# A change to a kernel

A Trainium2 kernel in raw Bass. Each change is traced through the code before it is run; then its result is given, and at the end why.

## The inputs

The reference program's inputs, by name, type and shape:

~~~text
x: float32 [12500, 256]
src: int32 [200000]
dst: int32 [200000]
L0_gnn_W: float32 [256, 512]
L0_gnn_b: float32 [256]
L0_ffn_router_w: float32 [8, 256]
L0_ffn_w1: float32 [8, 256, 256]
L0_ffn_b1: float32 [8, 256]
L0_ffn_w2: float32 [8, 256, 256]
L0_ffn_b2: float32 [8, 256]
~~~

## The kernel

This version passes the check below. Parts that the changes do not touch are left out, as marked.

~~~python
import concourse.bass as bass
from concourse import mybir
from concourse.alu_op_type import AluOpType as ALU
from contextlib import ExitStack
P = 128
N = 12500
D = 256
E = 8
EDGES = 200000
T = (N + P - 1) // P
TAIL = N - (T - 1) * P
NP = T * P
CH = 125
NCH = EDGES // CH
GC = 32
NG = NCH // GC
BITS = 7
EXP0 = 16
POW0 = 4 * 6
GA = 6
H1, H2 = 4, 25
TP = H1 * H2
assert TP >= T
KEY = 16384
B = 7
NB = T // B
XT = 256
RB = 14
R = 1 << RB
assert R >= NP + XT
NT = (2 * NP + E * (XT - 1)) // XT + 1
DUMMY = NT - 2 * NP // XT
ROWS = E * R + DUMMY * XT
SCALE = 64.0
EPS = 1e-5
class Count:
    def __init__(self, eng, sem):
        self.eng, self.sem, self.base, self.n = eng, sem, 0, 0
    def start(self, base):
        self.base, self.n = base, 0
    def done(self, instruction):
        instruction.then_inc(self.sem, 1)
        self.n += 1
    def settle(self):
        self.eng.wait_ge(self.sem, self.base + self.n)
def gnn_moe(nc, x, src_cols, edge_rows, wg, bg, rw, w1, b1, w2, b2, out):
    f32, f16, bf16, i32, u16, u8 = (mybir.dt.float32, mybir.dt.float16, mybir.dt.bfloat16, mybir.dt.int32, mybir.dt.uint16,
                               mybir.dt.uint8)
    ACT = mybir.ActivationFunctionType
    AX = mybir.AxisListType
    ds = bass.ds
    SIZE = {f32: 4, i32: 4, f16: 2, bf16: 2, u16: 2}
    agg_rows = nc.dram_tensor("agg_rows", [NP + P, D], f32).ap()
    tok_rows = nc.dram_tensor("tok_rows", [ROWS, 2 * D], f16).ap()
    y_rows = nc.dram_tensor("y_rows", [NT * XT, D], f32).ap()
    ctx = ExitStack()
    with ctx:
        def sb(name, shape, dt):
            return ctx.enter_context(nc.sbuf_tensor(name, shape, dt))
        def sem(name):
            return ctx.enter_context(nc.semaphore(name))
        xs = sb("xs", [P, T, D], f32)
        w1s = sb("w1s", [P, 2, E, 2, D], f16)
        w2s = sb("w2s", [P, 2, E, 2, D], f16)
        wgs = sb("wgs", [P, 2, 2, 2 * D], f16)
        rws = sb("rws", [P, 2, E], f32)
# ... lines 67 to 108 left out
            def __init__(self):
                self.at = 0
            def take(self, shape, dt):
                n = SIZE[dt]
                for s in shape[1:]:
                    n *= s
                a = arena[0:shape[0], self.at:self.at + n].bitcast(dt)
                self.at += (n + 31) // 32 * 32
                assert self.at <= arena_bytes, self.at
                names = "abcd"[:len(shape) - 1]
                if len(names) > 1:
                    a = a.rearrange(f"p ({' '.join(names)}) -> p {' '.join(names)}",
                                    **{k: s for k, s in zip(names, shape[1:])})
                return a
# ... lines 123 to 140 left out
        xl = one.take([P, 2, D], f16)
        pb = one.take([P, 2, D], f32)
        sf = one.take([P, 2, D], f32)
        wst = one.take([P, 2, D], f32)
        onesh = one.take([P, P], f16)
        brow = one.take([P, D], f16)
        bpart = xn[0:1, :, :].rearrange("p a d -> p (a d)").bitcast(f16)[:, 0:3 * D].rearrange("p (n d) -> p n d", d=D)
        brest = pb[0:1, 0, :]
        two = Arena()
        er = two.take([P, 2, B, 2 * CH], i32)
# ... lines 151 to 169 left out
        r7 = three.take([P, 8, B], f32)
        sidx = three.take([P, 2, 2, B], i32)
        pidx = three.take([P, 2, B], i32)
        four = Arena()
        xd = four.take([P, 2, 2, 2 * D], f16)
        xT = four.take([P, 2, 2, 2, XT], f16)
        h32 = four.take([P, 2, 2, XT], f32)
        hh = four.take([P, 2, 2, XT], f16)
        hl = four.take([P, 2, 2, XT], f16)
        yb = four.take([P, 2, 2, D], f32)
        four.at = (max(three.at, four.at) + 31) // 32 * 32
        tge = four.take([P, NT, E], f32)
        which = four.take([P, 2 * T], i32)
        whichf = four.take([P, 2 * T], f32)
        chosen = four.take([P, 2 * T, E], f32)
        b2s = four.take([P, E, D], f32)
        five = Arena()
        yg = five.take([P, 2, 2, B, D], f32)
        bank = [ctx.enter_context(nc.psum_tensor(f"bank{i}", [P, 512], f32)) for i in range(8)]
        s_src, s_small, s_wg = sem("s_src"), sem("s_small"), sem("s_wg")
        s_x = [sem(f"s_x{i}") for i in range(NB // 2)]
        s_wst = sem("s_wst")
        w_prep = sem("w_prep")
        zeroed, iota_ready, consts_ready = sem("zeroed"), sem("iota_ready"), sem("consts_ready")
        pool_done, vec_done = sem("pool_done"), sem("vec_done")
        passed, turn = sem("passed"), sem("turn")
        std_ready, ln_ready, var_ready = sem("std_ready"), sem("ln_ready"), sem("var_ready")
        onehots_ready, onehots_used, last_ready, last_taken = (sem("onehots_ready"), sem("onehots_used"),
                                                               sem("last_ready"), sem("last_taken"))
        xn_ready, xt_ready, xh_ready, xl_ready = sem("xn_ready"), sem("xt_ready"), sem("xh_ready"), sem("xl_ready")
        g_ready, self_added, agg_copied, self_copied = (sem("g_ready"), sem("self_added"), sem("agg_copied"),
                                                        sem("self_copied"))
        brow_zeroed, bparts_ready, s_brows, s_b2 = sem("brow_zeroed"), sem("bparts_ready"), sem("s_brows"), sem("s_b2")
        agg_stored = [sem("agg_stored0"), sem("agg_stored1")]
        s_brow = sem("s_brow")
        cid_ready, scaled, x32_ready = sem("cid_ready"), sem("scaled"), sem("x32_ready")
        er_full = [sem("er_full0"), sem("er_full1")]
        gat_ready = sem("gat_ready")
        consts3_ready = sem("consts3_ready")
        pidx_ready = sem("pidx_ready")
        pg_full = [sem("pg_full0"), sem("pg_full1")]
        pg_used = sem("pg_used")
        t_ready, tt_ready, ttc_ready, lg_ready = sem("t_ready"), sem("tt_ready"), sem("ttc_ready"), sem("lg_ready")
# ... lines 213 to 229 left out
        def tokens(a, t, n):
            return a[ds(t * P, n * P), :].rearrange("(s p) d -> p s d", p=P)
        @block.sync
        def _(sp):
            sp.dma_start(srcs, src_cols).then_inc(s_src, 16)
            sp.dma_start(bgs[:, :], bg.rearrange("(a d) -> a d", a=1).broadcast_to([P, D])).then_inc(s_small, 16)
            sp.dma_start(wgf, wg).then_inc(s_wg, 16)
            for c in range(len(s_x)):
                n = x_chunk if c < len(s_x) - 1 else x_chunk - 1
                sp.dma_start(xs[:, c * x_chunk:c * x_chunk + n, :], tokens(x, c * x_chunk, n)).then_inc(s_x[c], 16)
            sp.wait_ge(zeroed, 1)
            sp.dma_start(xs[0:TAIL, T - 1, :], x[(T - 1) * P:N, :]).then_inc(s_x[-1], 16)
            sp.dma_start(rws[:, :, :].rearrange("p a e -> p (a e)"), rw).then_inc(s_small, 16)
            sp.dma_start(b1s[:, :, :].rearrange("p a e -> p (a e)"), b1).then_inc(s_small, 16)
            sp.wait_ge(s_small, 48)
            sp.dma_start(agg_rows[NP:NP + P, :], bgs[:, :]).then_inc(s_brow, 16)
            sp.wait_ge(zt_ready, 1)
            for j in range(DUMMY):
                sp.dma_start(tok_rows[E * R + j * XT:E * R + (j + 1) * XT, :].rearrange("(h p) d -> p h d", p=P),
                             zt[:, :, :]).then_inc(dummies_stored, 16)
            sp.wait_ge(brow_zeroed, 1)
            sp.wait_ge(bparts_ready, 1)
            for n in range(3):
                sp.dma_start(brow[n:n + 1, :], bpart[:, n, :]).then_inc(s_brows, 16)
            def load_weight(w, e, u, k):
                if u >= 1:
                    sp.wait_ge(w_prep, u)
                sp.dma_start(wst, w[e, :, :].rearrange("(c k) f -> k c f", k=P)).then_inc(s_wst, 16)
            def store_agg(i):
                for k in range(2):
                    sp.wait_ge(agg_copied, 2 * i + k + 1)
                    sp.dma_start(agg_rows[ds((2 * i + k) * P, P), :], pb[:, k, :]).then_inc(agg_stored[k], 16)
            for u in range(2 * E):
                load_weight(w1 if u < E else w2, u % E, u, u % 2)
                store_agg(u)
            with sp.Fori(2 * E, T // 2) as i:
                store_agg(i)
            sp.wait_ge(zrow_ready, 1)
            sp.dma_start(b2s.rearrange("p a e -> p (a e)"),
                         b2.rearrange("e d -> (e d)").rearrange("(a n) -> a n", a=1).broadcast_to([P, E * D])
                         ).then_inc(s_b2, 16)
            sp.wait_ge(dummies_stored, 16 * DUMMY)
            for k in range(2):
                sp.wait_ge(scattered[k], 16 * 2 * B * (NB // 2))
            for e in range(E):
                row = sp.value_load(zrow[0:1, e:e + 1], min_val=0, max_val=E * R - XT)
                sp.dma_start(tok_rows[ds(row, XT), :].rearrange("(h p) d -> p h d", p=P),
                             zt[:, :, :]).then_inc(zeros_stored, 16)
            sp.wait_ge(zeros_stored, 16 * E)
            sp.wait_ge(tab_ready, 1)
            def load_tile(j, k):
                row = sp.value_load(tab[0:1, 1, ds(j, 1)], min_val=0, max_val=ROWS - XT)
                sp.dma_start(xd[:, k, :, :],
                             tok_rows[ds(row, XT), :].rearrange("(h p) d -> p h d", p=P)).then_inc(xd_full[k], 16)
            def store_tile(j, k):
                sp.wait_ge(y_taken, j + 1)
                sp.dma_start(y_rows[ds(j * XT, XT), :].rearrange("(h p) d -> p h d", p=P),
                             yb[:, k, :, :]).then_inc(y_stored[k], 16)
            for j in range(2):
                load_tile(j, j)
            for j in range(2):
                sp.wait_ge(xt4_ready, j + 1)
                load_tile(j + 2, j)
            with sp.Fori(0, NT // 2 - 2) as i:
                for k in range(2):
                    sp.wait_ge(xt4_ready, 2 * i + k + 3)
# ... lines 296 to 299 left out
            for k in range(2):
                sp.wait_ge(y_stored[k], 16 * (NT // 2))
            sp.sem_inc(experts_done, 1)
            with sp.Fori(0, NB - 1) as b:
                sp.wait_ge(out_ready, b + 1)
                sp.dma_start(tokens(out, b * B, B), xs[:, ds(b * B, B), :]).then_inc(s_out, 16)
# ... lines 306 to 310 left out
        def _(pool):
            did = Count(pool, pool_done)
            gp = nc.gpsimd
            gp.iota(iota, [[1, P], [0, 2]], 0, 0, allow_small_or_imprecise_dtypes=True).then_inc(iota_ready, 1)
            gp.memset(brow, 0.0).then_inc(brow_zeroed, 1)
            for j in range(GC):
                gp.memset(weigh[:, j // 2, :, j % 2], 2.0 ** (BITS * j + EXP0 - 127)).then_inc(iota_ready, 1)
            gp.memset(zt[:, :, :], 0.0).then_inc(zt_ready, 1)
            gp.memset(onesh, 1.0).then_inc(consts_ready, 1)
            did.done(gp.iota(pow2[:, :].bitcast(f32), [[1, NG]], POW0 // 4, 0, allow_small_or_imprecise_dtypes=True))
            gp.memset(xs[:, T - 1, :], 0.0).then_inc(zeroed, 1)
            gp.memset(one8[:, :], 1.0).then_inc(consts_ready, 1)
            gp.memset(zcol[:, :], 0.0).then_inc(consts_ready, 1)
            gp.memset(eps[:, :], EPS).then_inc(iota_ready, 1)
            gp.iota(nid[:, :], [[P, T]], 0, 1, allow_small_or_imprecise_dtypes=True).then_inc(consts_ready, 1)
            did.done(gp.memset(ident[:, :], 0.0))
            did.done(gp.memset(identh[:, :], 0.0))
            did.settle()
            gp.tensor_scalar(pow2[:, :], pow2[:, :].bitcast(f32), float(4 << 23), None, ALU.mult).then_inc(consts_ready, 1)
            for m in (ident, identh):
                gp.affine_select(out=m[:, :], in_=m[:, :], compare_op=ALU.not_equal, fill=1.0, base=0,
                                 pattern=[[-1, P]], channel_multiplier=1).then_inc(consts_ready, 1)
            def prepare_weight(ws, e, u, k):
                pool.wait_ge(s_wst, 16 * (u + 1))
                did.done(gp.tensor_scalar(wst, wst, SCALE, None, ALU.mult))
                did.settle()
                did.done(gp.tensor_copy(ws[:, 0, e, :, :], wst))
                did.settle()
                gp.tensor_tensor(ws[:, 1, e, :, :], wst, ws[:, 0, e, :, :], ALU.subtract).then_inc(w_prep, 1)
            def low_tokens(i, first):
                for k in range(2):
                    pool.wait_ge(x32_ready, 2 * i + k + 1)
                    if not first:
                        pool.wait_ge(g_ready, 2 * i + k - 1)
                    gp.tensor_tensor(xl[:, k, :], x32[:, k, :], xh[:, k, :], ALU.subtract).then_inc(xl_ready, 1)
            def add_self(i):
                for k in range(2):
                    pool.wait_ge(self_copied, 2 * i + k + 1)
                    xt_ = xs[:, ds(2 * i + k, 1), :].rearrange("p a d -> p (a d)")
                    gp.tensor_tensor(xt_, xt_, sf[:, k, :], ALU.add).then_inc(self_added, 1)
            gp.iota(kcode, [[KEY, CH]], KEY, 0, allow_small_or_imprecise_dtypes=True).then_inc(consts3_ready, 1)
            did.done(gp.memset(tri, 1.0))
            gp.memset(ones, 1.0).then_inc(consts3_ready, 1)
            gp.memset(msk, 0.0).then_inc(consts3_ready, 1)
            gp.memset(zero8, 0.0).then_inc(consts3_ready, 1)
            gp.iota(rank, [[-1, E]], E, 0, allow_small_or_imprecise_dtypes=True).then_inc(consts3_ready, 1)
            gp.iota(eoff, [[R, E]], 0, 0, allow_small_or_imprecise_dtypes=True).then_inc(consts3_ready, 1)
            did.settle()
            gp.affine_select(out=tri, in_=tri, compare_op=ALU.is_gt, fill=0.0, base=0,
                             pattern=[[1, P]], channel_multiplier=-1).then_inc(consts3_ready, 1)
            pool.wait_ge(s_small, 48)
            low_tokens(0, True)
            for u in range(2 * E):
                add_self(u)
                low_tokens(u + 1, False)
                prepare_weight(w1s if u < E else w2s, u % E, u, u % 2)
            with pool.Fori(2 * E, T // 2 - 1) as i:
                add_self(i)
                low_tokens(i + 1, False)
            add_self(T // 2 - 1)
            pool.wait_ge(cid_ready, 1)
            def gather_edges(b, k):
                pool.wait_ge(cid_ready, b + 2)
                pool.sem_inc(turn, 1)
                for s in range(B):
                    gp.indirect_dma_start(er[:, k, s, :], None, edge_rows,
                                          bass.IndirectOffsetOnAxis(cst[:, k, s:s + 1], 0)).then_inc(er_full[k], 16)
            with pool.Fori(0, NB // 2) as i:
                for k in range(2):
                    gather_edges(2 * i + k, k)
            pool.wait_ge(gat_ready, 1)
            for k in range(2):
                pool.wait_ge(agg_stored[k], 16 * (T // 2))
            pool.wait_ge(s_brow, 16)
            def gather_agg(b, k):
                pool.wait_ge(pidx_ready, b + 1)
                pool.sem_inc(turn, 1)
                for s in range(B):
                    gp.indirect_dma_start(pg[:, k, s, :], None, agg_rows,
                                          bass.IndirectOffsetOnAxis(pidx[:, k, s:s + 1], 0)).then_inc(pg_full[k], 16)
            def scatter_tokens(b, k):
                pool.wait_ge(sidx_ready, b + 1)
                pool.sem_inc(turn, 1)
                for s in range(B):
                    for r in range(2):
                        gp.indirect_dma_start(tok_rows, bass.IndirectOffsetOnAxis(sidx[:, k, r, s:s + 1], 0),
                                              thl[:, k, s, :], None).then_inc(scattered[k], 16)
            gather_agg(0, 0)
            with pool.Fori(0, NB // 2 - 1) as i:
                gather_agg(2 * i + 1, 1)
                scatter_tokens(2 * i, 0)
# ... lines 402 to 405 left out
            scatter_tokens(NB - 1, 1)
            pool.wait_ge(experts_done, 1)
            def gather_results(b, k):
                pool.wait_ge(yidx_ready, b + 1)
                pool.sem_inc(turn, 1)
                for s in range(B):
                    for r in range(2):
                        gp.indirect_dma_start(yg[:, k, r, s, :], None, y_rows,
                                              bass.IndirectOffsetOnAxis(yidx[:, k, r, s:s + 1], 0)
                                              ).then_inc(yg_full[k], 16)
            with pool.Fori(0, NB // 2) as i:
                for k in range(2):
                    gather_results(2 * i + k, k)
        @block.scalar
        def _(act):
            sc = nc.scalar
            act.wait_ge(var_ready, 1)
            act.wait_ge(iota_ready, 2 + GC)
            sc.activation(rstd[:, :], mv[:, :, 1], ACT.Sqrt, bias=eps[:, :]).then_inc(std_ready, 1)
            act.wait_ge(ln_ready, 1)
            act.wait_ge(s_brows, 48)
            def normalise(i):
                for k in range(2):
                    t = 2 * i + k
                    sc.activation(xn[:, k, :], xs[:, ds(t, 1), :].rearrange("p a d -> p (a d)"), ACT.Identity,
                                  bias=nmr[:, ds(t, 1)], scale=rstd[:, ds(t, 1)]).then_inc(xn_ready, 1)
            def take_transposed(i, first):
                for k in range(2):
                    act.wait_ge(xt_ready, 2 * i + k + 1)
                    sc.activation(xh[:, k, :], bank[k][:, 0:D], ACT.Copy).then_inc(xh_ready, 1)
                    if not first:
                        act.wait_ge(xl_ready, 2 * i + k - 1)
                    sc.activation(x32[:, k, :], bank[k][:, 0:D], ACT.Copy).then_inc(x32_ready, 1)
            def take_products(i, first):
                for k in range(2):
                    act.wait_ge(g_ready, 2 * i + k + 1)
                    if not first:
                        act.wait_ge(agg_stored[k], 16 * i)
                    sc.activation(pb[:, k, :], bank[5 + k][:, 0:D], ACT.Copy,
                                  scale=1.0 / SCALE).then_inc(agg_copied, 1)
                    if not first:
                        act.wait_ge(self_added, 2 * i + k - 1)
                    sc.activation(sf[:, k, :], bank[2 + k][:, 0:D], ACT.Copy,
                                  scale=1.0 / SCALE).then_inc(self_copied, 1)
            def scale_group(g):
                act.wait_ge(last_taken, g + 1)
                v = vbuf[:, ds(g, 1), :].rearrange("p a t -> p (a t)")
                sc.activation(v.bitcast(bf16), v, ACT.Copy, scale=pow2[:, ds(g, 1)].bitcast(f32)).then_inc(scaled, 1)
            def pair_step(i, first):
                normalise(i + 1)
                take_products(i, first)
                take_transposed(i + 1, False)
                scale_group(i)
            normalise(0)
            take_transposed(0, True)
            pair_step(0, True)
            with act.Fori(1, T // 2 - 1) as i:
                pair_step(i, False)
            take_products(T // 2 - 1, False)
            for g in range(T // 2 - 1, NG):
                scale_group(g)
            def token_batch(b, k):
                act.wait_ge(var_ready, b + 2)
                sc.activation(rstd[:, ds(b * B, B)], mv[:, ds(b * B, B), 1], ACT.Sqrt,
                              bias=eps[:, :]).then_inc(std_ready, 1)
                act.wait_ge(ln_ready, b + 2)
                for s in range(B):
                    t = b * B + s
                    sc.activation(t32[:, s, :], xs[:, ds(t, 1), :].rearrange("p a d -> p (a d)"), ACT.Identity,
                                  bias=nmr[:, ds(t, 1)], scale=rstd[:, ds(t, 1)]).then_inc(t_ready, 1)
                for s in range(B):
                    act.wait_ge(tt_ready, b * B + s + 1)
                    sc.activation(tT[:, s % 2, :], bank[s % 2][:, 0:D], ACT.Copy).then_inc(ttc_ready, 1)
                act.wait_ge(ldiff_ready, b + 1)
                sc.activation(lex, lg, ACT.Exp).then_inc(lexp_ready, 1)
            with act.Fori(0, NB // 2) as i:
                for k in range(2):
                    token_batch(2 * i + k, k)
            act.wait_ge(tab_ready, 1)
            def take_tokens(j, k, first):
                act.wait_ge(xt4_ready, j + 1)
                if not first:
                    act.wait_ge(h_ready, j - 1)
                sc.activation(xT[:, k, 0, :, :].rearrange("p a b -> p (a b)"),
                              bank[k][:, :].bitcast(f16)[:, 0:2 * XT], ACT.Copy).then_inc(xt4_hi, 1)
            def hidden(j, k, first):
                e = act.value_load(tab[0:1, 0, ds(j, 1)], min_val=0, max_val=E - 1)
                act.wait_ge(h_ready, j + 1)
                if not first:
                    act.wait_ge(hl_ready, j - 1)
                for c in range(2):
                    last = sc.activation(h32[:, k, c, :], bank[2 + k][:, c * XT:(c + 1) * XT], ACT.Gelu,
                                         bias=b1s[:, ds(e, 1), c], scale=1.0 / SCALE)
                last.then_inc(gelu_ready, 1)
            def step_of_two(i, first):
                for k in range(2):
                    take_tokens(2 * i + k + 2, k, False)
                    hidden(2 * i + k + 1, 1 - k, first and k == 0)
# ... lines 504 to 506 left out
            step_of_two(0, True)
            with act.Fori(1, NT // 2 - 1) as i:
                step_of_two(i, False)
            hidden(NT - 1, 1, False)
        @block.tensor
        def _(pe):
            mm = nc.tensor.matmul
            pe.wait_ge(consts_ready, 7)
            def group_of_chunks(g, k, first):
                pe.wait_ge(onehots_ready, g + 1)
                if not first:
                    pe.wait_ge(last_taken, g)
                for c in range(GC):
                    last = mm(bank[4][:, 0:TP], oh_lo[:, k, c // 2, :, c % 2], oh_hi[:, c // 2, :, c % 2],
                              start=(c == 0), stop=(c == GC - 1))
                last.then_inc(onehots_used, 1)
            def node_linear(i, k, first):
                pe.wait_ge(xh_ready, 2 * i + k + 1)
                pe.wait_ge(xl_ready, 2 * i + k + 1)
                if not first:
                    pe.wait_ge(self_copied, 2 * i + k - 1)
                    pe.wait_ge(agg_copied, 2 * i + k - 1)
                n = 0
                for c in range(2):
                    for a, w in ((xh, 0), (xh, 1), (xl, 0)):
                        for to, half in ((bank[2 + k], 0), (bank[5 + k], 1)):
                            mm(to[:, 0:D], a[:, k, c * P:(c + 1) * P], wgs[:, w, c, half * D:(half + 1) * D],
                               start=(n == 0), stop=(n == 5 and half == 0))
                        n += 1
                mm(bank[5 + k][:, 0:D], onesh, brow, start=False, stop=True).then_inc(g_ready, 1)
            def node_transposes(i, first):
                for k in range(2):
                    pe.wait_ge(xn_ready, 2 * i + k + 1)
                    if not first:
                        pe.wait_ge(x32_ready, 2 * i + k - 1)
                    for c in range(2):
                        last = nc.tensor.transpose(bank[k][:, c * P:(c + 1) * P], xn[:, k, c * P:(c + 1) * P],
                                                   ident[:, :])
                    last.then_inc(xt_ready, 1)
            def pair_step(i, first):
                node_transposes(i + 1, False)
                node_linear(i, 0, first)
                node_linear(i, 1, first)
# ... lines 550 to 552 left out
            node_transposes(0, True)
            pair_step(0, True)
            group_of_chunks(GA, 0, False)
            pair_step(1, False)
            group_of_chunks(GA + 1, 1, False)
            with pe.Fori(1, (NG - GA) // 2) as i:
                for u in range(2):
                    pair_step(2 * i + u, False)
                    group_of_chunks(2 * i + GA + u, u, False)
            with pe.Fori(NG - GA, T // 2 - 1) as i:
                pair_step(i, False)
            node_linear(T // 2 - 1, 0, False)
            node_linear(T // 2 - 1, 1, False)
            pe.wait_ge(consts3_ready, 7)
            def token_batch(b, k, first):
                for s in range(B + 1):
                    if s < B:
                        pe.wait_ge(t_ready, b * B + s + 1)
                        if not (first and s < 2):
                            pe.wait_ge(ttc_ready, b * B + s - 1)
                        for c in range(2):
                            last = nc.tensor.transpose(bank[s % 2][:, c * P:(c + 1) * P],
                                                       t32[:, s, c * P:(c + 1) * P], ident[:, :])
                        last.then_inc(tt_ready, 1)
                    if s >= 1:
                        q = s - 1
                        pe.wait_ge(ttc_ready, b * B + q + 1)
                        for c in range(2):
                            last = mm(bank[2][:, q * E:(q + 1) * E], tT[:, q % 2, c * P:(c + 1) * P], rws[:, c, :],
                                      start=(c == 0), stop=(c == 1))
                last.then_inc(lg_ready, 1)
                pe.wait_ge(msk_ready, b + 1)
                places = bank[3][:, 0:(B + 1) * E]
                mm(places, tri, msk.rearrange("p a e -> p (a e)"), start=True, stop=False)
                for s in range(B):
                    n = B - s
                    last = mm(bank[3][:, (s + 1) * E:(B + 1) * E].rearrange("p (a e) -> p a e", e=E), ones,
                              msk[:, s:s + 1, :].broadcast_to([P, n, E]), start=False, stop=(s == B - 1))
                last.then_inc(pos_ready, 1)
            token_batch(0, 0, True)
            token_batch(1, 1, False)
            with pe.Fori(1, NB // 2) as i:
                for k in range(2):
                    token_batch(2 * i + k, k, False)
            pe.wait_ge(tab_ready, 1)
            pe.wait_ge(w_prep, 2 * E)
            def tile_in(i, k, j, first):
                pe.wait_ge(xd_full[k], 16 * i + 16)
                if not first:
                    pe.wait_ge(xt4_hi, j - 1)
                    pe.wait_ge(xt4_lo, j - 1)
                for w in range(2):
                    flip = bank[k + 6 * w][:, :].bitcast(f16)
                    for c in range(2):
                        for h in range(2):
                            at = c * XT + h * P
                            last = nc.tensor.transpose(flip[:, at:at + P],
                                                       xd[:, k, h, w * D + c * P:w * D + (c + 1) * P], identh[:, :])
                last.then_inc(xt4_ready, 1)
            def expert_of(j):
                return pe.value_load(tab[0:1, 0, ds(j, 1)], min_val=0, max_val=E - 1)
            def tile_hidden(j, k, e, first):
                pe.wait_ge(xt4_hi, j + 1)
                pe.wait_ge(xt4_lo, j + 1)
                if not first:
                    pe.wait_ge(gelu_ready, j - 1)
                for f in range(2):
                    n = 0
                    for c in range(2):
                        for w, a in ((0, 0), (0, 1), (1, 0)):
                            last = mm(bank[2 + k][:, f * XT:(f + 1) * XT],
                                      w1s[:, w, ds(e, 1), c, f * P:(f + 1) * P].rearrange("p a f -> p (a f)"),
                                      xT[:, k, a, c, :], start=(n == 0), stop=(n == 5))
                            n += 1
                last.then_inc(h_ready, 1)
            def tile_out(j, k, e, first):
                pe.wait_ge(hh_ready, j + 1)
                pe.wait_ge(hl_ready, j + 1)
                if not first:
                    pe.wait_ge(y_taken, j - 1)
                n = 0
                for c in range(2):
                    for a, w in ((hh, 0), (hl, 0), (hh, 1)):
                        for h in range(2):
                            last = mm(bank[4 + k][:, h * D:(h + 1) * D], a[:, k, c, h * P:(h + 1) * P],
                                      w2s[:, w, ds(e, 1), c, :].rearrange("p a d -> p (a d)"),
                                      start=(n == 0 and h == 0), stop=(n == 5 and h == 1))
                        n += 1
                last.then_inc(y_ready, 1)
            def step_of_two(i, first):
                e = [expert_of(2 * i), expert_of(2 * i + 1), expert_of(2 * i + 2)]
                for k in range(2):
                    j = 2 * i + k
                    tile_in(i + 1, k, j + 2, False)
                    tile_hidden(j + 1, 1 - k, e[k + 1], first and k == 0)
                    tile_out(j, k, e[k], first)
# ... lines 649 to 651 left out
            step_of_two(0, True)
            with pe.Fori(1, NT // 2 - 1) as i:
                step_of_two(i, False)
            e = [expert_of(NT - 2), expert_of(NT - 1)]
# ... lines 656 to 659 left out
        def _(dve):
            ve = nc.vector
            did = Count(dve, vec_done)
            def step(instruction):
                did.done(instruction)
                did.settle()
            dve.wait_ge(s_src, 16)
            step(ve.tensor_scalar(part, srcs, P - 1, None, ALU.bitwise_and))
            step(ve.tensor_copy(lo7, part))
            step(ve.tensor_scalar(srcs, srcs, 7, None, ALU.logical_shift_right))
            step(ve.tensor_scalar(part, srcs, 41.0, None, ALU.mult))
            step(ve.tensor_scalar(part, part, 10, None, ALU.logical_shift_right))
            did.done(ve.tensor_copy(hi1, part))
            did.done(ve.scalar_tensor_tensor(hi2, part, -float(H2), srcs, ALU.mult, ALU.add))
            dve.wait_ge(s_small, 48)
            step(ve.tensor_scalar(brest, bgs[0:1, :], SCALE, None, ALU.mult))
            for n in range(3):
                step(ve.tensor_copy(bpart[:, n, :], brest))
                if n < 2:
                    step(ve.tensor_tensor(brest, brest, bpart[:, n, :], ALU.subtract))
            dve.sem_inc(bparts_ready, 1)
            dve.wait_ge(s_wg, 16)
            did.done(ve.tensor_scalar(wgf, wgf, SCALE, None, ALU.mult))
            did.settle()
            did.done(ve.tensor_copy(wgs[:, 0, :, :].rearrange("p a b -> p (a b)"), wgf))
            did.settle()
            did.done(ve.tensor_tensor(wgs[:, 1, :, :].rearrange("p a b -> p (a b)"), wgf,
                                      wgs[:, 0, :, :].rearrange("p a b -> p (a b)"), ALU.subtract))
            before = did.n
            def layer_statistics(b):
                for s in range(B):
                    did.done(ve.bn_stats(bst3[:, s, :], xs[:, ds(b * B + s, 1), :].rearrange("p a d -> p (a d)")))
                did.settle()
                dve.sem_inc(passed, 1)
                for s in range(B):
                    did.done(ve.bn_aggr(mvb[:, s, :], bst3[:, s, :]))
                did.settle()
                did.done(ve.tensor_copy(mv[:, ds(b * B, B), :], mvb[:, :, :]))
            dve.wait_ge(iota_ready, 2 + GC)
            dve.wait_ge(consts_ready, 7)
            def pairs(table, g):
                return table[:, ds(g * GC, GC)].rearrange("p (c q) -> p c q", q=2).unsqueeze(2)
            def low_onehots(g, k, first):
                if not first:
                    dve.wait_ge(onehots_used, g - 1)
                ve.tensor_tensor(oh_lo[:, k, :, :, :], iota[0:CH, :, :].unsqueeze(1).broadcast_to([CH, GC // 2, P, 2]),
                                 pairs(lo7, g).broadcast_to([CH, GC // 2, P, 2]), ALU.is_equal)
            def high_onehots(g, first):
                if not first:
                    dve.wait_ge(onehots_ready, g)
                did.done(ve.tensor_tensor(oh_1, iota[0:CH, 0:H1, :].unsqueeze(1).broadcast_to([CH, GC // 2, H1, 2]),
# ... lines 711 to 713 left out
                did.settle()
                did.done(ve.tensor_tensor(oh_1, oh_1, weigh, ALU.mult))
                did.settle()
                if not first:
                    dve.wait_ge(onehots_used, g)
                for a in range(H1):
                    last = ve.tensor_tensor(oh_hi[:, :, a * H2:(a + 1) * H2, :], oh_2,
                                            oh_1[:, :, a:a + 1, :].broadcast_to([CH, GC // 2, H2, 2]), ALU.mult)
                last.then_inc(onehots_ready, 1)
            def take_group(g):
                dve.wait_ge(onehots_used, g + 1)
                sums = bank[4][:, 0:T].bitcast(u16).rearrange("p (t h) -> p t h", h=2)
                ve.tensor_scalar(vbuf[:, ds(g, 1), :].rearrange("p a t -> p (a t)"), sums[:, :, 1], 7, None,
                                  ALU.logical_shift_right).then_inc(last_taken, 1)
            def group(g, k, first, base):
                did.start(base)
                low_onehots(g, k, isinstance(g, int) and g < 2)
                if not first:
                    take_group(g - 1)
                high_onehots(g, first)
            per = 2 * B + 1
            for c in range(len(s_x)):
                if c < GA:
                    group(c, c % 2, c == 0, before)
                    before += 3
                dve.wait_ge(s_x[c], 16 if c < len(s_x) - 1 else 32)
                for k in range(2):
                    did.start(before)
                    layer_statistics(2 * c + k)
                    before += per
            did.settle()
            dve.sem_inc(var_ready, 1)
            dve.wait_ge(std_ready, 1)
            did.done(ve.reciprocal(rstd[:, :], rstd[:, :]))
            did.settle()
            ve.scalar_tensor_tensor(nmr[:, :], mv[:, :, 0], -1.0, rstd[:, :], ALU.mult, ALU.mult).then_inc(ln_ready, 1)
            before += 1
            with dve.Fori(GA // 2, NG // 2) as i:
# ... lines 752 to 769 left out
            def give_chunks(b, k):
                ve.tensor_copy(cst[:, k, :], cid[:, ds(b * B, B)]).then_inc(cid_ready, 1)
            def edge_batch(b, k, i, ahead):
                dve.wait_ge(er_full[k], 16 * B * i + 16 * B)
                did.done(ve.tensor_tensor(ekey, er[:, k, :, CH:2 * CH],
# ... lines 775 to 803 left out
            def give_rows(b, k):
                did.done(ve.tensor_copy(pidx[:, k, :], gat[:, ds(b * B, B)]))
                did.settle()
                dve.sem_inc(pidx_ready, 1)
            def token_batch(b, k, i, first, ahead):
                def bc(a):
                    return a.unsqueeze(2).broadcast_to([P, B, E])
# ... lines 811 to 823 left out
                step(ve.reciprocal(rb, rb))
                ve.scalar_tensor_tensor(nb, mv[:, ds(b * B, B), 0], -1.0, rb, ALU.mult, ALU.mult).then_inc(ln_ready, 1)
                dve.wait_ge(t_ready, b * B + B)
                if not first:
# ... lines 828 to 844 left out
                def pick(top, hot):
                    step(ve.tensor_reduce(top, pr, AX.X, ALU.max))
                    step(ve.tensor_tensor(tmp, pr, bc(top), ALU.is_equal))
                    step(ve.tensor_tensor(tmp, tmp, rk, ALU.mult))
                    step(ve.tensor_reduce(q, tmp, AX.X, ALU.max))
                    step(ve.tensor_tensor(hot, rk, bc(q), ALU.is_equal))
# ... lines 851 to 922 left out
            def take_tokens(j, k, first):
                dve.wait_ge(xt4_ready, j + 1)
                if not first:
                    dve.wait_ge(h_ready, j - 1)
                ve.tensor_copy(xT[:, k, 1, :, :].rearrange("p a b -> p (a b)"),
                               bank[6 + k][:, :].bitcast(f16)[:, 0:2 * XT]).then_inc(xt4_lo, 1)
            def split_hidden(j, k, first):
                dve.wait_ge(gelu_ready, j + 1)
                if not first:
                    dve.wait_ge(y_ready, j - 1)
                ve.tensor_copy(hh[:, k, :, :], h32[:, k, :, :]).then_inc(hh_ready, 1)
                dve.wait_ge(hh_ready, j + 1)
                ve.tensor_tensor(hl[:, k, :, :], h32[:, k, :, :], hh[:, k, :, :], ALU.subtract).then_inc(hl_ready, 1)
            def take_results(i, j, k, first):
                e = dve.value_load(tab[0:1, 0, ds(j, 1)], min_val=0, max_val=E - 1)
                dve.wait_ge(y_ready, j + 1)
                if not first:
                    dve.wait_ge(y_stored[k], 16 * i)
                bias = b2s[:, ds(e, 1), :].broadcast_to([P, 2, D])
                ve.scalar_tensor_tensor(yb[:, k, :, :], bank[4 + k][:, :].rearrange("p (h d) -> p h d", h=2),
                                        1.0 / SCALE, bias, ALU.mult, ALU.add).then_inc(y_taken, 1)
            def step_of_two(i, first):
                for k in range(2):
                    j = 2 * i + k
                    take_tokens(j + 2, k, False)
                    split_hidden(j + 1, 1 - k, first and k == 0)
                    take_results(i, j, k, first)
# ... lines 950 to 958 left out
            take_results(NT // 2 - 1, NT - 1, 1, False)
            def give_slots(b, k, base):
                did.start(base)
                did.done(ve.tensor_copy(yidx[:, k, :, :], slots[:, :, ds(b * B, B)]))
                did.settle()
                dve.sem_inc(yidx_ready, 1)
            def result_batch(b, k, i, ahead, base):
                did.start(base)
                dve.wait_ge(yg_full[k], 16 * 2 * B * i + 16 * 2 * B)
# ... lines 968 to 985 left out
def kernel(x, src, dst, L0_gnn_W, L0_gnn_b, L0_ffn_router_w, L0_ffn_w1, L0_ffn_b1, L0_ffn_w2, L0_ffn_b2):
# ... lines 987 to 1006 left out
    args = [nc.dram_tensor(k, v.shape, mb.dt.from_np(v.dtype), kind="ExternalInput").ap() for k, v in arrays.items()]
    out = nc.dram_tensor("out", (N, D), mb.dt.float32, kind="ExternalOutput").ap()
# ... lines 1009 to 1011 left out
~~~

## The check

Each version is built for the chip and then run in the instruction-level simulator with its race detector on. The run must end, and the outputs must be finite and agree with the reference within bounds. A version can fail by a data race, a semaphore race, a deadlock, NaN or inf, wrong values, a read of memory that it has not written, or a refusal by the build. The simulator fills memory that was never written with NaN and refuses most reads of bytes that still belong to an earlier tile.

## Change 1, to the kernel above

~~~diff
--- before.py
+++ after.py
@@ -251,18 +251,28 @@
             sp.wait_ge(bparts_ready, 1)
             for n in range(3):
                 sp.dma_start(brow[n:n + 1, :], bpart[:, n, :]).then_inc(s_brows, 16)
-            def load_weight(w, e, u, k):
-                if u >= 1:
-                    sp.wait_ge(w_prep, u)
-                sp.dma_start(wst, w[e, :, :].rearrange("(c k) f -> k c f", k=P)).then_inc(s_wst, 16)
+            def load_weight(w, e, c):
+                sp.dma_start(wst[:, c, :], w[ds(e, 1), c * P:(c + 1) * P, :].rearrange("e k f -> k (e f)")
+                             ).then_inc(s_wst, 16)
             def store_agg(i):
                 for k in range(2):
                     sp.wait_ge(agg_copied, 2 * i + k + 1)
                     sp.dma_start(agg_rows[ds((2 * i + k) * P, P), :], pb[:, k, :]).then_inc(agg_stored[k], 16)
-            for u in range(2 * E):
-                load_weight(w1 if u < E else w2, u % E, u, u % 2)
-                store_agg(u)
-            with sp.Fori(2 * E, T // 2) as i:
+            def store_and_load(i, c, w, e):
+                store_agg(i)
+                sp.wait_ge(w_prep, i + 1)
+                load_weight(w, e, c)
+            for c in range(2):
+                load_weight(w1, 0, c)
+            with sp.Fori(0, E - 1) as e:
+                for c in range(2):
+                    store_and_load(2 * e + c, c, w1, e + 1)
+            for c in range(2):
+                store_and_load(2 * E - 2 + c, c, w2, 0)
+            with sp.Fori(0, E - 1) as e:
+                for c in range(2):
+                    store_and_load(2 * E + 2 * e + c, c, w2, e + 1)
+            with sp.Fori(4 * E - 2, T // 2) as i:
                 store_agg(i)
             sp.wait_ge(zrow_ready, 1)
             sp.dma_start(b2s.rearrange("p a e -> p (a e)"),
@@ -330,13 +340,16 @@
             for m in (ident, identh):
                 gp.affine_select(out=m[:, :], in_=m[:, :], compare_op=ALU.not_equal, fill=1.0, base=0,
                                  pattern=[[-1, P]], channel_multiplier=1).then_inc(consts_ready, 1)
-            def prepare_weight(ws, e, u, k):
-                pool.wait_ge(s_wst, 16 * (u + 1))
-                did.done(gp.tensor_scalar(wst, wst, SCALE, None, ALU.mult))
-                did.settle()
-                did.done(gp.tensor_copy(ws[:, 0, e, :, :], wst))
-                did.settle()
-                gp.tensor_tensor(ws[:, 1, e, :, :], wst, ws[:, 0, e, :, :], ALU.subtract).then_inc(w_prep, 1)
+            def prepare_weight(ws, e, u, c, base):
+                did.start(base)
+                pool.wait_ge(s_wst, 16 * u + 16)
+                pool.sem_inc(turn, 1)
+                did.done(gp.tensor_scalar(wst[:, c, :], wst[:, c, :], SCALE, None, ALU.mult))
+                did.settle()
+                high, low = (ws[:, n, ds(e, 1), c, :].rearrange("p e f -> p (e f)") for n in range(2))
+                did.done(gp.tensor_copy(high, wst[:, c, :]))
+                did.settle()
+                gp.tensor_tensor(low, wst[:, c, :], high, ALU.subtract).then_inc(w_prep, 1)
             def low_tokens(i, first):
                 for k in range(2):
                     pool.wait_ge(x32_ready, 2 * i + k + 1)
@@ -360,11 +373,15 @@
                              pattern=[[1, P]], channel_multiplier=-1).then_inc(consts3_ready, 1)
             pool.wait_ge(s_small, 48)
             low_tokens(0, True)
-            for u in range(2 * E):
-                add_self(u)
-                low_tokens(u + 1, False)
-                prepare_weight(w1s if u < E else w2s, u % E, u, u % 2)
-            with pool.Fori(2 * E, T // 2 - 1) as i:
+            before_w = did.n
+            for n, ws in ((0, w1s), (2 * E, w2s)):
+                with pool.Fori(0, E) as e:
+                    for c in range(2):
+                        u = 2 * e + (n + c)
+                        add_self(u)
+                        low_tokens(u + 1, False)
+                        prepare_weight(ws, e, u, c, before_w + 2 * u)
+            with pool.Fori(4 * E, T // 2 - 1) as i:
                 add_self(i)
                 low_tokens(i + 1, False)
             add_self(T // 2 - 1)
@@ -436,32 +453,35 @@
                     if not first:
                         act.wait_ge(xl_ready, 2 * i + k - 1)
                     sc.activation(x32[:, k, :], bank[k][:, 0:D], ACT.Copy).then_inc(x32_ready, 1)
-            def take_products(i, first):
-                for k in range(2):
-                    act.wait_ge(g_ready, 2 * i + k + 1)
-                    if not first:
-                        act.wait_ge(agg_stored[k], 16 * i)
-                    sc.activation(pb[:, k, :], bank[5 + k][:, 0:D], ACT.Copy,
-                                  scale=1.0 / SCALE).then_inc(agg_copied, 1)
-                    if not first:
-                        act.wait_ge(self_added, 2 * i + k - 1)
-                    sc.activation(sf[:, k, :], bank[2 + k][:, 0:D], ACT.Copy,
-                                  scale=1.0 / SCALE).then_inc(self_copied, 1)
+            def take_products(i, k, first):
+                act.wait_ge(g_ready, 2 * i + k + 1)
+                if not first:
+                    act.wait_ge(agg_stored[k], 16 * i)
+                sc.activation(pb[:, k, :], bank[5 + k][:, 0:D], ACT.Copy, scale=1.0 / SCALE).then_inc(agg_copied, 1)
+                if not first:
+                    act.wait_ge(self_added, 2 * i + k - 1)
+                sc.activation(sf[:, k, :], bank[2 + k][:, 0:D], ACT.Copy, scale=1.0 / SCALE).then_inc(self_copied, 1)
             def scale_group(g):
                 act.wait_ge(last_taken, g + 1)
                 v = vbuf[:, ds(g, 1), :].rearrange("p a t -> p (a t)")
                 sc.activation(v.bitcast(bf16), v, ACT.Copy, scale=pow2[:, ds(g, 1)].bitcast(f32)).then_inc(scaled, 1)
-            def pair_step(i, first):
-                normalise(i + 1)
-                take_products(i, first)
+            def pair_step(i, first, ahead):
+                take_products(i, 0, first)
+                if ahead:
+                    act.wait_ge(xt_ready, 2 * i + 4)
+                    normalise(i + 2)
+                take_products(i, 1, first)
                 take_transposed(i + 1, False)
                 scale_group(i)
             normalise(0)
             take_transposed(0, True)
-            pair_step(0, True)
-            with act.Fori(1, T // 2 - 1) as i:
-                pair_step(i, False)
-            take_products(T // 2 - 1, False)
+            normalise(1)
+            pair_step(0, True, True)
+            with act.Fori(1, T // 2 - 2) as i:
+                pair_step(i, False, True)
+            pair_step(T // 2 - 2, False, False)
+            take_products(T // 2 - 1, 0, False)
+            take_products(T // 2 - 1, 1, False)
             for g in range(T // 2 - 1, NG):
                 scale_group(g)
             def token_batch(b, k):
@@ -595,7 +615,7 @@
                 for k in range(2):
                     token_batch(2 * i + k, k, False)
             pe.wait_ge(tab_ready, 1)
-            pe.wait_ge(w_prep, 2 * E)
+            pe.wait_ge(w_prep, 4 * E)
             def tile_in(i, k, j, first):
                 pe.wait_ge(xd_full[k], 16 * i + 16)
                 if not first:
~~~

### Trace

1. The diff, hunk by hunk.
 - SP: `load_weight(w, e, c)` now moves half `c` of an expert's matrix into `wst[:, c, :]` and adds 16 to `s_wst`. `store_and_load` pairs `store_agg(i)` with a wait on `w_prep`. The static loop becomes `Fori` loops.
 - Pool: `prepare_weight` works on one half, with `did.start(base)`, a wait `16 * u + 16` on `s_wst` and `sem_inc(turn, 1)`.
 - Pool loop: two `Fori(0, E)` loops give u = 0..31, then `Fori(4 * E, T // 2 - 1)`.
 - ACT: `take_products` is split by k, and `normalise(i + 2)` moves between the halves behind a wait on `xt_ready`. It touches `xn`, `pb`, `sf` and banks 2, 3, 5, 6.
 - PE: the wait on `w_prep` goes from 16 to 32.

2. Counts on SP. T = 98, so T // 2 = 49; E = 8. Two loads go ahead of any store. The first `Fori(0, 7)` gives i = 0..13 with `w1` experts 1..7. The static pair gives i = 14, 15 with `w2` expert 0. The second `Fori` gives i = 16..29 with `w2` experts 1..7. The last loop runs i = 30..48. That is 49 stores and 2 + 14 + 2 + 14 = 32 loads. On Pool u runs 0..15, then 16..31, then 32..47, then `add_self(48)`. Each `prepare_weight` raises `w_prep` once, 32 in all, which matches `pe.wait_ge(w_prep, 4 * E)`.

3. Does each half hold the right data? Load number u has c = u % 2 and is the half of rows `c * P:(c + 1) * P` of expert u // 2 within its matrix. Pool writes `ws[:, n, ds(e, 1), c, :]` with the same c and e, for u = 17: `w2s`, e = 0, c = 1; the SP load for it came from i = 15, `w2`, 0, c = 1. The DRAM view `[1, 128, 256]` rearranged to `[128, 256]` has the shape of `wst[:, c, :]`. Values and shapes agree.

4. The Pool counter. Before the loop `did.done` ran for the `pow2` iota, two identity memsets and `tri`: `before_w` = 4. Each `prepare_weight` calls `done` twice, so unit u starts from 4 + 2u; its settles wait for 5 + 2u and 6 + 2u. For u = 31 those are 67 and 68, and the running total reaches 68. Counts are exact.

5. Reuse of a `wst` half. Load u + 2 overwrites half u % 2, and `store_and_load(u, ...)` waits `w_prep` >= u + 1. The increment rides on the last reader of that half, `gp.tensor_tensor(low, wst[:, c, :], high, ALU.subtract)`. `w_prep` is raised in unit order, and u + 1 is reached only when unit u is done, since unit u + 1 waits on its own later work after its `settle`. The overwrite is ordered.

6. The fill side of the same buffer. Are the two loads told apart by the Pool wait? The start is
 `for c in range(2): load_weight(w1, 0, c)`
with no wait between the two, so halves 0 and 1 are in flight together, both adding to the single `s_wst`. Pool unit 0 then runs `pool.wait_ge(s_wst, 16)`. The old code had one load at a time, because load u waited for `w_prep` >= u, so 16(u + 1) could only mean that load u had landed.
 Here the increments of load 1 can count toward 16 before load 0 has finished. The Trainium skill's DMA page says that a DMA's 16 comes as separate increments from engines that finish independently, and that with two DMAs in flight on one semaphore the wait can pass before the first has fully landed. Issue from the same SP queue does not help: the same page says completion is not FIFO per issuing engine. With 14 from load 0 and 2 from load 1, the wait is met while part of `wst[:, 0, :]` is still to be written.

7. Does some other wait order load 0 before load 1's increments? SP reaches load 1 immediately after load 0; between the two stands nothing. In the steady state, load u + 2 is issued after `w_prep` >= u + 1, while load u + 1 may still be in flight, since unit u waited only for 16u + 16. So unit u + 1's wait of 16(u + 1) + 16 can be met in part by load u + 2. The ambiguity is present at the start by construction and on later trips as well. The other double buffers here use one semaphore per slot (`agg_stored[k]`, `er_full[k]`, `xd_full[k]`), and shared ones such as `s_small` and `s_brows` are waited on at their full totals, 48. `s_wst` at 16 of 32 outstanding is neither.

8. ACT's `xn` reuse. `normalise(1)` follows `take_transposed(0, True)`, which waited for `xt_ready` 1 and 2, so the transposes of pair 0 have read `xn`. In `pair_step(i)` the wait is `xt_ready` >= 2i + 4, raised by `node_transposes(i + 1)`, the last readers of `xn` for pair i + 1. For i = 46: 96; pairs 0..47 give 96. The last `normalise` is then pair 48, and `pair_step(47, False, False)` adds none. Pair count 49 is covered.

9. Could the moved wait hang? PE's `pair_step(i)` issues `node_transposes(i + 1)` first, needing `xn_ready` 2i + 3 and 2i + 4 (given in ACT's previous step) and `x32_ready` 2i + 1 and 2i + 2 (given by `take_transposed(i)`, also previous). So `xt_ready` 2i + 4 does not depend on ACT's present step. `take_products(i, 1)` needs `self_added` 2i, from Pool's `add_self(i - 1)`. Pool unit i - 1 waits for load i - 1, issued by SP after store i - 3. SP's `store_agg(i)` precedes its wait on `w_prep`, so `agg_stored` for ACT's next trip is not held behind it. No cycle appears.

10. `normalise(i + 2)` reads `xs` tiles 2i + 4 and 2i + 5, while `add_self` up to pair i writes tiles up to 2i + 1; its write to those later tiles waits for `self_copied`, a later ACT instruction. Disjoint and ordered.

11. Operands: the Pool instructions touch SBUF only, with `ds(e, 1)` folded into one free dim. `turn` has no waiter in the printed lines, and other loops already raise it. A later arena's reuse of `wst` bytes comes after Pool's own later waits. Part of the body of `edge_batch` is left out, and nothing here depends on it.

12. Weighing. Counts, slot reuse, `xn` ordering and liveness hold. The fault is step 6: two loads outstanding on `s_wst` with a wait at half their sum. It stands at the very first weight unit whatever the timing of the rest, and a stale read of `wst` would be its consequence rather than a separate cause. The forecast is that the check reports a semaphore race on `s_wst`.

Verdict before the run: it fails with a semaphore race (chance of passing: 6 in 100).

### Result

The version failed with a semaphore race.

~~~text
SemaphoreRace: Pool (I-679) waits for semaphore $110 s_wst >= 16, which can be met by SP (I-82) (incremented it to 16) and also by SP (I-83) (incremented it to 32): on hardware the wait may pass after either.
~~~

## Trying a fix

Step 6 found this fault. I-82 and I-83 are the loads of `wst` halves 0 and 1, and I-679 is unit 0's wait for 16. Each half needs its own semaphore, counted by trips; waiting for 32 would give up the overlap, and step 7's later trips need the same cure.

~~~diff
--- before.py
+++ after.py
@@ -189,5 +189,5 @@
         s_src, s_small, s_wg = sem("s_src"), sem("s_small"), sem("s_wg")
         s_x = [sem(f"s_x{i}") for i in range(NB // 2)]
-        s_wst = sem("s_wst")
+        s_wst = [sem("s_wst0"), sem("s_wst1")]
         w_prep = sem("w_prep")
         zeroed, iota_ready, consts_ready = sem("zeroed"), sem("iota_ready"), sem("consts_ready")
@@ -254,5 +254,5 @@
             def load_weight(w, e, c):
                 sp.dma_start(wst[:, c, :], w[ds(e, 1), c * P:(c + 1) * P, :].rearrange("e k f -> k (e f)")
-                             ).then_inc(s_wst, 16)
+                             ).then_inc(s_wst[c], 16)
             def store_agg(i):
                 for k in range(2):
@@ -343,5 +343,5 @@
             def prepare_weight(ws, e, u, c, base):
                 did.start(base)
-                pool.wait_ge(s_wst, 16 * u + 16)
+                pool.wait_ge(s_wst[c], 16 * u + 16)
                 pool.sem_inc(turn, 1)
                 did.done(gp.tensor_scalar(wst[:, c, :], wst[:, c, :], SCALE, None, ALU.mult))
@@ -381,5 +381,5 @@
                         add_self(u)
                         low_tokens(u + 1, False)
-                        prepare_weight(ws, e, u, c, before_w + 2 * u)
+                        prepare_weight(ws, e, e + n // 2, c, before_w + 2 * u)
             with pool.Fori(4 * E, T // 2 - 1) as i:
                 add_self(i)
~~~

Half `c` is loaded once for each of 16 matrices, and Pool now waits for 16(e + n // 2) + 16, which runs from 16 to 256 on each semaphore. The next load of a half follows `w_prep` >= u + 1, raised after that wait, so it cannot be mistaken. One more semaphore is taken. The remaining risk is a use of `s_wst` in a left-out line or a second fault in the new loops; the other counts recounted from the code agree. Chance of passing: 85 in 100.

The patched version passed the check.

The pass confirms that separate counts for the two halves of `wst` remove the race, and it shows no second fault in the simulator; the patched version was not run on a chip. The patch cures the fault. It gives up none of the prefetch, adds no wait and costs one more semaphore. The printed lines show no other place to mend for this slip.

## Why change 1 failed

The rule that decides this is on the Trainium skill's DMA page: one semaphore per in-flight slot, not one per stream. Where a wait counts a DMA's increments, an increment outside its count is safe only when ordered after the wait or after the increments it counted, and load 1's were ordered after neither.

The removed loader waited `w_prep` >= u before load u, so one load was in flight.

By that page a chip would be harmed too: Pool could scale a `wst` half still being written.

The trace in hindsight. Step 6 decided it, and step 7 rightly extended it to later trips. Recounted: 14 + 2 + 14 + 19 = 49 stores, 32 loads, settles of 67 and 68 at u = 31, `xt_ready` 96 at i = 46. In step 3 the expert is u // 2 only for u < 16; from u = 16 on it is u // 2 - 8, as the step's own e = 0 for u = 17 shows. Step 5 concludes rightly that the overwrite is ordered, but its reason is incomplete: the settles of unit u + 1 wait on `pool_done`, which the last `tensor_tensor` of unit u does not raise, so they cover it only through the order in which Pool's instructions complete. `w_prep` counts in unit order because each Q7 core takes the Pool instructions in program order and an instruction completes only when all eight cores have finished it. Step 11's remark that a later arena reuses `wst` bytes after "Pool's own later waits" names no wait, and the arena layout and the source of `cid_ready` are partly left out, so it is a guess. The patched version keeps the ACT reordering and the `Fori` loops of steps 2 and 8 to 10, and its pass supports those in the simulator only.

To carry over. When a single-buffered load becomes a prefetch of two slots, check whether both DMAs in flight still add to one semaphore that is waited on below their combined total. If they do, and nothing orders the uncounted increments after the wait or after the counted ones, give each slot its own semaphore, or wait for the full total and give up the overlap.
